# A change to a kernel

A Trainium2 kernel in raw Bass. Each change is traced through the code before it is run; then its result is given, and at the end why.

## The inputs

From the reference program:

~~~python
kernel_name = 'mk_xattn_ffn_d2_seqx_r8_b5cb1b'
~~~

The reference program's inputs, by name, type and shape:

~~~text
x: float32 [4, 512, 128]
ctx_1024: float32 [4, 77, 128]
mask_Bx1xSxS2_ik1: int32 [4, 1, 512, 77]
L0_xattn_W_q: float32 [128, 128]
L0_xattn_b_q: float32 [128]
L0_xattn_W_k: float32 [128, 128]
L0_xattn_b_k: float32 [128]
L0_xattn_W_v: float32 [128, 128]
L0_xattn_b_v: float32 [128]
L0_xattn_W_o: float32 [128, 128]
L0_xattn_b_o: float32 [128]
L0_ffn_ln1_g: float32 [128]
L0_ffn_ln1_b: float32 [128]
L0_ffn_ln2_g: float32 [128]
L0_ffn_ln2_b: float32 [128]
L0_ffn_wq: float32 [128, 128]
L0_ffn_bq: float32 [128]
L0_ffn_wk: float32 [128, 128]
L0_ffn_bk: float32 [128]
L0_ffn_wv: float32 [128, 128]
L0_ffn_bv: float32 [128]
L0_ffn_wo: float32 [128, 128]
L0_ffn_bo: float32 [128]
L0_ffn_gate_w: float32 [128, 8]
L0_ffn_gate_b: float32 [8]
L0_ffn_w1: float32 [8, 128, 512]
L0_ffn_b1: float32 [8, 512]
L0_ffn_w2: float32 [8, 512, 128]
L0_ffn_b2: float32 [8, 128]
L1_xattn_Wq: float32 [128, 128]
L1_xattn_bq: float32 [128]
L1_xattn_Wkv: float32 [128, 256]
L1_xattn_bkv: float32 [256]
L1_xattn_Wo: float32 [128, 128]
L1_xattn_bo: float32 [128]
L1_ffn_w_router: float32 [128]
L1_ffn_W1: float32 [128, 512]
L1_ffn_b1: float32 [512]
L1_ffn_W2: float32 [512, 128]
L1_ffn_b2: float32 [128]
~~~

## The kernel

This version passes the check below. Parts that the changes do not touch are left out, as marked.

~~~python
from contextlib import ExitStack
import concourse.bass as bass
from concourse import mybir
F32 = mybir.dt.float32
BF16 = mybir.dt.bfloat16
I32 = mybir.dt.int32
ALU = mybir.AluOpType
ACT = mybir.ActivationFunctionType
AX = mybir.AxisListType
B, S, D, SC = 4, 512, 128, 77
H = 16
DK = D // H
P = 128
NT = S // P
G, HG = 4, 4
NE, F = 8, 512
NF = F // P
TOPK = S // 2
EPS = 1e-5
PROD = 9 * DK
ALIBI = 6
CORNER = S - (S - SC) - 1
BIG = 2.0 ** 60
QSCALE = DK ** -0.5
MAXROW = P - 3
SCP = 96
W_NAMES = ["q0", "k0", "v0", "o0", "q1", "k1", "v1", "o1", "q2", "k2", "v2", "o2"]
C_NAMES = ["bq0", "bk0", "bq1", "bk1", "bq2", "bk2", "g1", "c1", "g2", "c2"]
R_NAMES = ["bv0", "bo0", "bv1", "bo1", "bv2", "bo2", "fb2", "router"]
RING = 3
NPROBS = [8, 4]
LEAD = 8
KINDS = {
    "load": (None, [("sp", 2.0)], []),
    "ctx": ("act_took", [("pe", 0.2), ("act", 0.3)], ["load"]),
    "mask": ("act_took", [("dve", 0.4), ("pe", 0.4), ("act", 0.5)], ["load"]),
    "z": ("act_took", [("pe", 0.9), ("act", 0.5)], ["norm"]),
    "q": ("act_took", [("pe", 1.0), ("act", 0.5)], ["z"]),
    "k": ("act_took", [("pe", 1.0), ("act", 0.5)], ["z"]),
    "rows": ("act_took", [("pe", 0.5), ("act", 0.5), ("dma", 2.5)], ["parts"]),
    "o": ("act_took", [("pe", 0.9), ("act", 0.5)], ["heads"]),
    "hot": ("act_took", [("pe", 0.5), ("act", 0.5)], ["logit"]),
    "ctxkv": ("dve_took", [("pe", 0.4), ("dve", 0.4)], ["ctx"]),
    "v": ("dve_took", [("pe", 0.9), ("dve", 0.9)], ["z"]),
    "heads": ("dve_took", [("pe", 0.9), ("dve", 0.5)], ["strips"]),
    "attn": ("dve_took", [("pe", 0.9), ("dve", 0.6)], ["o"]),
    "logit": ("dve_took", [("pe", 0.4), ("dve", 1.0)], ["z"]),
    "bias": ("dve_took", [("pe", 0.4), ("dve", 0.6)], ["hot"]),
    "rank": ("dve_took", [("pe", 0.9), ("dve", 6.0)], ["score"]),
    "max": ("max_taken", [("pe", 0.25), ("dve", 0.6)], ["split", "ctxsplit"]),
    "exp": ("probs", [("pe", 0.25), ("act", 0.48)], ["rows"]),
    "up": ("mid", [("pe", 0.9), ("act", 0.6)], ["z"]),
    "fup": ("mid", [("pe", 0.9), ("act", 0.6)], ["z"]),
    "split": (None, [("dve", 2.2), ("dma", 8.0)], ["q", "k"]),
    "ctxsplit": (None, [("dve", 0.8), ("dma", 8.0)], ["ctxkv"]),
    "parts": (None, [("dve", 0.6)], ["max"]),
    "pv": (None, [("pe", 0.8)], ["exp"]),
    "strips": (None, [("act", 0.5)], ["pv"]),
    "stats": (None, [("dve", 1.9), ("pool", 1.0)], ["attn", "acc", "load", "norm"]),
    "norm": (None, [("dve", 0.9)], ["stats"]),
    "residual": (None, [("pool", 1.0)], []),
    "base": (None, [("dve", 0.6)], []),
    "down": (None, [("pe", 0.9)], ["up", "fup"]),
    "acc": (None, [("dve", 1.0)], ["down"]),
    "score": (None, [("dve", 2.0), ("act", 1.5)], ["norm"]),
    "sum": (None, [("dve", 1.2)], ["down", "score"]),
    "out": (None, [("dve", 1.1)], ["sum"]),
}
USES_RING = {k for k, kind in KINDS.items() if kind[0]}
class Step:
    def __init__(self, st, kind, a=0, x=0):
        self.st, self.kind, self.a, self.x = st, kind, a, x
        self.n, self.bank, self.freed = 0, None, None
def attention_steps(st, a):
    steps, groups = [], G
    per = HG * NT if a == 1 else NT
    exps = HG * NT if a == 1 else HG
    emitted = 0
    def add(kind, x=0):
        steps.append(Step(st, kind, a, x))
    def take(n):
        nonlocal emitted
        for _ in range(n):
            if emitted < groups * per:
                add("max", emitted)
            emitted += 1
            if a == 1:
                if emitted % per == 0 and emitted <= groups * per:
                    add("parts", emitted // per - 1)
                if emitted % per == 3 and per < emitted < (groups + 1) * per:
                    add("rows", emitted // per - 1)
    if a == 1:
        take(per + LEAD)
    else:
        take(groups * per)
        add("parts")
        add("rows")
    total = groups * exps
    for e in range(total + 12):
        if e < total:
            add("exp", e)
            if a == 1:
                take(1)
        if e >= 5 and (e - 5) % HG == 0 and (e - 5) // HG < total // HG:
            k = (e - 5) // HG
            add("pv", k)
            if (k + 1) % (exps // HG) == 0:
                add("strips", (k + 1) // (exps // HG) - 1)
        if e >= exps + 4 and (e - exps - 4) % exps == 3 and (e - exps - 4) // exps < groups:
            add("heads", (e - exps - 4) // exps)
    have = {s.x for s in steps if s.kind == "heads"}
    for g in range(groups):
        if g not in have:
            add("heads", g)
    add("o")
    add("attn")
    return steps
def stream_steps(st):
    steps = []
    def add(kind, a=0, x=0):
        steps.append(Step(st, kind, a, x))
    if st == 0:
        add("load")
        add("ctx")
        add("mask")
        add("ctxkv")
        add("stats", 0)
        add("ctxsplit")
        add("norm", 0)
        add("residual", 0)
        add("z", 0)
        add("q", 0)
        add("split", 0, 0)
        steps += attention_steps(0, 0)
        add("stats", 1)
        add("norm", 1)
        add("stats", 2)
        add("residual", 1)
        add("norm", 2)
        add("z", 1)
        add("q", 1)
        add("k", 1)
        add("v", 1)
        add("split", 1, 0)
        add("split", 1, 1)
        steps += attention_steps(0, 1)
    else:
        add("load")
        add("stats", 0)
        add("base")
        add("norm", 0)
        add("z", 0)
        add("ctx")
        add("logit")
        add("up", 0, (0, 0))
        add("up", 0, (0, 1))
        add("hot")
        add("ctxkv")
        add("bias")
        add("ctxsplit")
        tiles = [(e, f) for e in range(NE) for f in range(NF)]
        for n, (e, f) in enumerate(tiles):
            if n + 2 < len(tiles):
                add("up", 0, tiles[n + 2])
            add("down", 0, (e, f))
            if f == NF - 1:
                add("acc", 0, e)
        add("stats", 1)
        add("residual", 2)
        add("norm", 1)
        add("z", 2)
        add("q", 2)
        add("split", 2, 0)
        steps += attention_steps(1, 2)
        add("stats", 2)
        add("norm", 2)
        add("z", 3)
        add("score")
        add("fup", 0, 0)
        add("fup", 0, 1)
        add("rank")
        for f in range(NF):
            if f + 2 < NF:
                add("fup", 0, f + 2)
            add("down", 1, (0, f))
        add("sum")
        add("out")
    seen = {}
    for s in steps:
        key = KINDS[s.kind][0] or s.kind
        s.n = seen.get(key, 0)
        seen[key] = s.n + 1
    ring = [s for s in steps if s.kind in USES_RING]
    for u, s in enumerate(ring):
        s.bank = u % RING
        if u >= RING:
            before = ring[u - RING]
            s.freed = (KINDS[before.kind][0], before.n + 1)
        else:
            before = [b for v, b in enumerate(ring) if v % RING == s.bank][-1]
            s.freed = (KINDS[before.kind][0], 0)
    return steps, seen
STEPS, TOTAL = zip(*[stream_steps(st) for st in range(2)])
def merged():
    free = {}
    done = [{}, {}]
    bank_free = [{}, {}]
    at, order = [0, 0], []
    starts = {}
    def start(q):
        ready = [done[q.st].get(k, 0.0) for k in KINDS[q.kind][2]]
        if q.kind == "exp" and q.a == 1:
            ready = [starts.get(("rows", q.x // (HG * NT)), 0.0)]
        if q.bank is not None:
            ready.append(bank_free[q.st].get(q.bank, 0.0))
        engine = KINDS[q.kind][1][0][0]
        return max([free.get(engine, 0.0)] + ready)
    while any(at[st] < len(STEPS[st]) for st in range(2)):
        ways = [(start(STEPS[st][at[st]]), at[st] / len(STEPS[st]), st) for st in range(2) if at[st] < len(STEPS[st])]
        when, _, st = min(ways)
        q = STEPS[st][at[st]]
        at[st] += 1
        order.append(q)
        for engine, us in KINDS[q.kind][1]:
            when = when if engine == "dma" else max(when, free.get(engine, 0.0))
            when += us
            if engine != "dma":
                free[engine] = when
        done[st][q.kind] = when
        if q.kind == "rows" and q.a == 1:
            starts["rows", q.x] = when
        if q.bank is not None:
            bank_free[st][q.bank] = when
    return order
def find(st, kind, a=None, x=None):
    return next(s for s in STEPS[st] if s.kind == kind and a in (None, s.a) and x in (None, s.x))
def build(nc, t):
    ctx = ExitStack()
    def sb(name, shape, dt=F32):
        return ctx.enter_context(nc.sbuf_tensor(name, shape, dt))
    def bank(name):
        return ctx.enter_context(nc.psum_tensor(name, [P, 512], F32))
    def sem(name):
        return ctx.enter_context(nc.semaphore(name))
    with ctx:
        w_sb = sb("w_sb", [P, len(W_NAMES), D])
        W = {n: w_sb[:, k, :] for k, n in enumerate(W_NAMES)}
        c_sb = sb("c_sb", [P, len(C_NAMES)])
        C = {n: c_sb[:, k:k + 1] for k, n in enumerate(C_NAMES)}
        qbias = sb("qbias", [P, 3])
        r_sb = sb("r_sb", [P, len(R_NAMES), D])
        R = {n: r_sb[:, k, :] for k, n in enumerate(R_NAMES)}
        gate_w = sb("gate_w", [P, NE])
        gate_b = sb("gate_b", [P, NE])
        w1 = sb("w1", [P, NE, F])
        b1 = sb("b1", [P, NE, NF])
        w2 = sb("w2", [P, NE, NF, D])
        b2 = sb("b2", [NE, D])
        fw1 = sb("fw1", [P, F])
        fb1 = sb("fb1", [P, NF])
        fw2 = sb("fw2", [P, NF, D])
        ident = sb("ident", [P, P])
        identb = sb("identb", [P, P], BF16)
        eye4 = sb("eye4", [SC, HG, SC], BF16)
        lower = sb("lower", [P, P])
        falling = sb("falling", [P, NE])
        halfneg = sb("halfneg", [P, NT])
        slopes = sb("slopes", [SC, 3, H, SC], BF16)
        corner = sb("corner", [SC, P], BF16)
        x0 = sb("x0", [P, NT, D])
        x1 = sb("x1", [P, NT, D])
        u1 = sb("u1", [P, NT, D])
        y = sb("y", [P, NT, D])
        x2 = sb("x2", [P, NT, D])
        x3 = sb("x3", [P, NT, D])
        mask_in = sb("mask_in", [P, NT, SC], I32)
        mask_neg = sb("mask_neg", [P, NT, SC], BF16)
        maskT = sb("maskT", [SCP, S], BF16)
        logit = sb("logit", [P, NT, NE])
        top = sb("top", [P, NT])
        hot = sb("hot", [P, NT, NE])
        pick = sb("pick", [P, NT, NE])
        hotT = sb("hotT", [NE, S])
        score = sb("score", [P, NT])
        junk = sb("junk", [P, S])
        counts = sb("counts", [P, NT, 3])
        rank = sb("rank", [P, NT])
        esig = sb("esig", [P, NT])
        weight = sb("weight", [P, NT])
        kp = sb("kp", [P, 3, S], BF16)
        qst01 = sb("qst01", [P, H, S], BF16)
        qst = [qst01, qst01, sb("qst2", [P, H, S], BF16)]
        kst = [sb("kst0", [P, H, SCP], BF16), sb("kst1", [P, H, S], BF16), sb("kst2", [P, H, SCP], BF16)]
        vx = [sb("vx0", [SCP, 1, H, 32]), sb("vx1", [P, NT, H, 32]), sb("vx2", [SCP, 1, H, 32])]
        class Stream:
            def __init__(self, st):
                def own(name, shape, dt=F32):
                    return sb(f"{name}_{st}", shape, dt)
                self.z = own("z", [P, NT, D])
                self.zT = own("zT", [P, S])
                self.res = own("res", [P, NT, D])
                self.stats = own("stats", [P, NT, 6])
                self.meanvar = own("meanvar", [P, NT, 2])
                self.vareps = own("vareps", [P, NT])
                self.rstd = own("rstd", [P, NT])
                self.lin = own("lin", [P, S])
                self.rest = own("rest", [P, S])
                self.qp = own("qp", [P, 3, S], BF16)
                self.ctx_in = own("ctx_in", [SC, D])
                self.ctxT = own("ctxT", [P, SC])
                self.kc = own("kc", [P, SC])
                self.kcr = own("kcr", [P, SC])
                self.kcp = own("kcp", [P, 3, SC], BF16)
                self.negmax = own("negmax", [P, NT, H])
                self.negrest = own("negrest", [P, NT, H])
                self.negp = own("negp", [P, NT, 3, H], BF16)
                self.mT = own("mT", [3 * H, S], BF16)
                self.probs = own("probs", [P, NPROBS[st], S])
                self.strips = self.lin
                self.rden = own("rden", [P, NT, HG])
                self.ring = [bank(f"ring{st}_{k}") for k in range(RING)]
                self.acc = bank(f"acc{st}")
        streams = [Stream(0), Stream(1)]
        mid = streams[1].probs
        counted = {
            "sync": "x_loaded ctx_loaded mask_loaded kctx_filled q_filled k_filled rows_filled stored",
            "tensor": "for_act for_dve max_scores scores for_mid pv_done down_done",
            "scalar": "act_took probs mid strips_ready sig_ready",
            "vector": "dve_took max_taken mask_num var_ready z_ready split_done kctx_parts kctx_lin max_parts "
                      "base_ready acc_done score_ready weight_ready summed out_ready",
            "gpsimd": "rstd_ready res_ready",
        }
        batch_counts = [{
            "x_loaded": 16 * (1 - st), "ctx_loaded": 16, "mask_loaded": 16 * (1 - st), "kctx_filled": 16 * 9,
            "stored": 16 * st, "q_filled": 16 * 9 * (2 - st), "k_filled": 16 * 9 * (1 - st),
            "rows_filled": 16 * sum(q.kind == "rows" for q in STEPS[st]),
            "for_act": TOTAL[st]["act_took"], "for_dve": TOTAL[st]["dve_took"], "max_scores": TOTAL[st]["max_taken"],
            "scores": TOTAL[st]["probs"], "for_mid": TOTAL[st].get("mid", 0), "pv_done": TOTAL[st]["pv"],
            "down_done": TOTAL[st].get("down", 0), "strips_ready": G * (2 - st), "sig_ready": st,
            "mask_num": 1 - st, "var_ready": 3, "z_ready": 3, "split_done": TOTAL[st]["split"], "kctx_parts": 1,
            "kctx_lin": 1, "max_parts": TOTAL[st]["parts"], "base_ready": st, "acc_done": NE * st,
            "score_ready": st, "weight_ready": st, "summed": st, "out_ready": st,
            "rstd_ready": 3, "res_ready": TOTAL[st]["residual"],
            "act_took": TOTAL[st]["act_took"], "dve_took": TOTAL[st]["dve_took"], "max_taken": TOTAL[st]["max_taken"],
            "probs": TOTAL[st]["probs"], "mid": TOTAL[st].get("mid", 0),
        } for st in range(2)]
        signals = [{n: sem(f"{n}_{st}") for names in counted.values() for n in names.split()} for st in range(2)]
        sig0, sig1 = signals
        per_batch = {signals[st][n]: count for st in range(2) for n, count in batch_counts[st].items()}
        consts, consts2, ones, ones1, cleared, cleared1, padded, pool_chain, qbias_ready, dma_order = (
            sem(n) for n in ("consts", "consts2", "ones", "ones1", "cleared", "cleared1", "padded", "pool_chain",
                             "qbias_ready", "dma_order"))
        chains = [sem(f"dve_chain{k}") for k in range(3)]
        def start_at_one(eng, name):
            for st in range(2):
                for n in counted[name].split():
                    eng.sem_inc(signals[st][n], 1)
        def counter(eng):
            def at(semaphore, b, count):
                per = per_batch[semaphore]
                if isinstance(b, int):
                    return per * b + (1 + count)
                value = eng.alloc_register()
                eng.reg_add(value, eng.to_reg(per * b), 1 + count)
                return value
            return at
        def run(eng, body):
            for q in STEPS[0]:
                body(0, q, 0)
            with eng.Fori(0, B - 1) as j:
                for q in merged():
                    body(j + 1 if q.st == 0 else j, q, 1)
            for q in STEPS[1]:
                body(B - 1, q, 2)
        N_CONST, N_CONST2 = 7, 16
        block = ctx.enter_context(nc.Block())
        @block.sync
        def _(sp):
            start_at_one(sp, "sync")
            def constants():
                for dst, name in [(ident, "ident"), (halfneg, "halfneg"), (c_sb, "c"), (w_sb, "w"),
                                  (identb, "identb"), (eye4, "eye4")]:
                    sp.dma_start(dst[:], t[name]).then_inc(consts, 16)
                sp.dma_start(r_sb[:], t["r"].partition_broadcast(P)).then_inc(consts, 16)
                sp.wait_ge(cleared, 3)
                sp.dma_start(kst[0][MAXROW:P, :, 0:SC], t["kones"][:, :, 0:SC]).then_inc(ones, 16)
            def constants_of_later_steps():
                sp.wait_ge(cleared1, 3)
                sp.dma_start(kst[1][MAXROW:P], t["kones"]).then_inc(ones1, 16)
                sp.dma_start(kst[2][PROD:PROD + ALIBI, :, 0:SC], t["kalibi"]).then_inc(consts2, 16)
                sp.dma_start(kst[2][MAXROW:P, :, 0:SC], t["kones"][:, :, 0:SC]).then_inc(consts2, 16)
                sp.dma_start(qst[2][PROD:PROD + ALIBI], t["qalibi"]).then_inc(consts2, 16)
                sp.dma_start(gate_b[:], t["gate_b"].partition_broadcast(P)).then_inc(consts2, 16)
                for dst, name in [(slopes, "slopes"), (corner, "corner"), (fb1, "fb1"), (b1, "b1"), (b2, "b2"),
                                  (gate_w, "gate_w"), (lower, "lower"), (falling, "falling"), (w1, "w1"), (w2, "w2"),
                                  (fw1, "fw1"), (fw2, "fw2")]:
                    sp.dma_start(dst[:], t[name]).then_inc(consts2, 16)
            def spread(dst, parts, width, filled, is_query):
                for i3 in range(3):
                    for j3 in range(3):
                        row = (i3 * 3 + j3) * DK
                        to = dst[row:row + DK, :, 0:width]
                        sp.dma_start(to.rearrange("d h t -> d (h t)") if width == S else to,
                                     parts[:, i3 if is_query else j3, :]).then_inc(filled, 16)
            at = counter(sp)
            def body(b, q, section):
                st, v, sig = q.st, streams[q.st], signals[q.st]
                if q.kind == "load":
                    took = at(sig["for_act"], b, 0)
                    if st == 0:
                        masked, added = at(sig["mask_num"], b, 0), at(sig["res_ready"], b, 0)
                        sp.wait_ge(sig["mask_num"], masked)
                        sp.wait_ge(sig["res_ready"], added)
                    sp.wait_ge(sig["for_act"], took)
                    sp.sem_inc(dma_order, 1)
                    if st == 0:
                        sp.dma_start(x0[:], t["x"][bass.ds(b, 1)].rearrange("o (t p) d -> p (o t) d", p=P))\
                            .then_inc(sig0["x_loaded"], 16)
                    sp.dma_start(v.ctx_in[:], t["ctx"][bass.ds(b, 1)].rearrange("o k d -> (o k) d"))\
                        .then_inc(sig["ctx_loaded"], 16)
                    if st == 0:
                        sp.dma_start(mask_in[:], t["mask"][bass.ds(b, 1)].rearrange("o e (t p) k -> p (o e t) k", p=P))\
                            .then_inc(sig0["mask_loaded"], 16)
                    if section == 0:
                        constants()
                elif q.kind == "ctxsplit":
                    sp.wait_ge(sig["kctx_parts"], at(sig["kctx_parts"], b, 1))
                    spread(kst[2 * st], v.kcp, SC, sig["kctx_filled"], False)
                elif q.kind == "split":
# ... lines 430 to 432 left out
                    else:
                        spread(kst[1], kp, S, sig["k_filled"], False)
                elif q.kind == "rows":
                    nh, h0 = (HG, q.x * HG) if q.a == 1 else (H, 0)
                    sp.wait_ge(sig["act_took"], at(sig["act_took"], b, q.n + 1))
                    sp.dma_start(qst[q.a][MAXROW:P, h0:h0 + nh].rearrange("p h t -> p (h t)"),
                                 v.mT[0:3 * nh, :]).then_inc(sig["rows_filled"], 16)
                    if section == 0 and q.a == 0:
                        constants_of_later_steps()
                elif q.kind == "out":
# ... lines 443 to 449 left out
        def _(pool):
# ... lines 451 to 458 left out
            def body(b, q, section):
# ... lines 460 to 464 left out
                elif q.kind == "residual":
# ... lines 466 to 475 left out
                    nc.gpsimd.tensor_tensor(v.res[:], x[:], R[f"bo{q.a}"].unsqueeze(1).to_broadcast([P, NT, D]),
                                            ALU.add)\
                        .then_inc(sig["res_ready"], 1)
                    if section == 0 and q.a == 0:
                        pool.wait_ge(sig0["res_ready"], 1 + 1)
                        for k, clear in enumerate((kst[1][P // 2:P], kst[2][:], qst[2][P // 2:P])):
                            if k:
                                pool.wait_ge(cleared1, k)
# ... lines 484 to 487 left out
        def _(act):
# ... lines 489 to 493 left out
            def body(b, q, _):
                st, v, sig = q.st, streams[q.st], signals[q.st]
                if KINDS[q.kind][0] == "act_took":
                    src = v.ring[q.bank]
                    src_b = src[:, 0:256].bitcast(BF16)
# ... lines 499 to 501 left out
                    elif q.kind == "mask":
                        ins = nc.scalar.activation(maskT[0:SC], src_b[0:SC, :], ACT.Copy)
                    elif q.kind == "z" and (st, q.a) in ((0, 1), (1, 0)):
                        g, c = ("g1", "c1") if st == 0 else ("g2", "c2")
                        ins = nc.scalar.activation(v.zT[:], src[:], ACT.Identity, bias=C[c], scale=C[g])
                    elif q.kind in ("z", "o"):
                        ins = nc.scalar.activation(v.zT[:], src[:], ACT.Copy)
                    elif q.kind in ("q", "k"):
# ... lines 510 to 513 left out
                        else:
                            ins = nc.scalar.activation(v.lin[:], src[:], ACT.Identity, bias=C["bk1"])
                    elif q.kind == "rows":
                        nh = HG if q.a == 1 else H
                        rows = find(st, "parts", q.a, q.x).n
                        act.wait_ge(sig["rows_filled"], at(sig["rows_filled"], b, 16 * rows))
                        ins = nc.scalar.activation(v.mT[0:3 * nh, :], src_b[0:3 * nh, :], ACT.Copy)
                    elif q.kind == "hot":
                        ins = nc.scalar.activation(hotT[:], src[0:NE, :], ACT.Copy)
                    ins.then_inc(sig["act_took"], 1)
                elif q.kind == "exp":
                    rows = P if q.a == 1 else SCP
                    act.wait_ge(sig["scores"], at(sig["scores"], b, q.n + 1))
                    act.wait_ge(sig["pv_done"], at(sig["pv_done"], b, max(q.n - NPROBS[st] + HG, 0) // HG))
                    nc.scalar.activation(v.probs[0:rows, q.n % NPROBS[st]], v.ring[q.bank][0:rows, :], ACT.Exp)\
                        .then_inc(sig["probs"], 1)
                elif q.kind == "strips":
                    groups = G * (q.a if st == 0 else 0) + q.x
                    last = find(st, "pv", q.a, (q.x + 1) * (NT if q.a == 1 else 1) - 1)
                    act.wait_ge(sig["pv_done"], at(sig["pv_done"], b, last.n + 1))
                    before = [s for s in STEPS[st] if s.kind == "heads"]
                    act.wait_ge(sig["for_dve"], at(sig["for_dve"], b, before[groups - 1].n + 1 if groups else 0))
                    nc.scalar.activation(v.strips[:], v.acc[:], ACT.Copy).then_inc(sig["strips_ready"], 1)
                elif q.kind == "up":
                    act.wait_ge(sig["for_mid"], at(sig["for_mid"], b, q.n + 1))
                    act.wait_ge(sig1["down_done"], at(sig1["down_done"], b, max(q.n - NF + 1, 0)))
                    e, f = q.x
                    nc.scalar.activation(mid[:, f], v.ring[q.bank][:], ACT.Relu, bias=b1[:, e, f:f + 1])\
                        .then_inc(sig["mid"], 1)
                elif q.kind == "fup":
                    act.wait_ge(sig["for_mid"], at(sig["for_mid"], b, q.n + 1))
                    nc.scalar.activation(mid[:, q.x], v.ring[q.bank][:], ACT.Gelu_apprx_tanh, bias=fb1[:, q.x:q.x + 1])\
# ... lines 546 to 551 left out
        def _(pe):
# ... lines 553 to 557 left out
            def transposes(dst, src, eye):
                for k in range(NT):
                    ins = nc.tensor.transpose(dst[:, k * P:(k + 1) * P], src(k), eye)
                return ins
            at = counter(pe)
            def body(b, q, section):
                st, v, sig = q.st, streams[q.st], signals[q.st]
                if st == 1 and not waited[0]:
                    waited[0] = True
                    pe.wait_ge(consts2, 16 * N_CONST2)
# ... lines 568 to 580 left out
                elif q.kind == "mask":
                    pe.wait_ge(sig0["mask_num"], at(sig0["mask_num"], b, 1))
                    transposes(dst_b[0:SC], lambda k: mask_neg[:, k, :], identb[:]).then_inc(sig["for_act"], 1)
                elif q.kind == "z":
                    norm = [[0, 2], [0, None, 1, 2]][st][a]
                    pe.wait_ge(sig["z_ready"], at(sig["z_ready"], b, norm + 1))
                    transposes(dst, lambda k: v.z[:, k, :], ident[:]).then_inc(sig["for_act"], 1)
                elif q.kind in ("q", "k"):
                    pe.wait_ge(sig["act_took"], at(sig["act_took"], b, find(st, "z", a).n + 1))
                    nc.tensor.matmul(dst[:], W[f"{q.kind}{a}"], v.zT[:], start=True, stop=True)\
                        .then_inc(sig["for_act"], 1)
                elif q.kind == "v":
# ... lines 593 to 595 left out
                    ins.then_inc(sig["for_dve"], 1)
                elif q.kind == "max":
                    if section == 0 and x == 0:
                        pe.wait_ge([ones, ones1][a], 16)
                    if x == 0:
# ... lines 601 to 607 left out
                    else:
# ... lines 609 to 621 left out
                        for c in range(HG):
                            h = g * HG + c
                            ins = nc.tensor.matmul(dst[:, c * SC:(c + 1) * SC], qst[a][0:MAXROW, h, k * P:(k + 1) * P],
                                                   kst[a][0:MAXROW, h, 0:SC], start=first and c == 0, stop=True,
                                                   skip_group_check=True)
                    ins.then_inc(sig["max_scores"], 1)
                elif q.kind == "rows":
                    nh = HG if a == 1 else H
                    pe.wait_ge(sig["max_parts"], at(sig["max_parts"], b, find(st, "parts", a, x).n + 1))
                    for k in range(NT):
                        cols = v.negp[:, k].rearrange("p a h -> p (a h)")
                        for r0 in range(0, 3 * nh, 32):
                            r1 = min(3 * nh, r0 + 32)
                            ins = nc.tensor.transpose(dst_b[r0:r1, k * P:(k + 1) * P], cols[:, r0:r1], identb[:])
                    ins.then_inc(sig["for_act"], 1)
                elif q.kind == "exp":
                    if a == 1:
                        g, k, c = x // (HG * NT), x % (HG * NT) // HG, x % HG
# ... lines 640 to 657 left out
                    ins.then_inc(sig["scores"], 1)
                elif q.kind == "pv":
                    pe.wait_ge(sig["probs"], at(sig["probs"], b, HG * (q.n + 1)))
                    g, k = divmod(x, NT) if a == 1 else (x, 0)
# ... lines 662 to 669 left out
                    for c in range(HG):
                        ins = nc.tensor.matmul(v.acc[32 * c:32 * c + 32, :], vx[a][:, k, g * HG + c, :],
                                               v.probs[0:m, (HG * q.n + c) % NPROBS[st], :], start=k == 0,
                                               stop=(k == NT - 1 or a != 1))
                    ins.then_inc(sig["pv_done"], 1)
                elif q.kind == "heads":
                    pe.wait_ge(sig["strips_ready"], at(sig["strips_ready"], b, G * (a if st == 0 else 0) + x + 1))
                    transposes(dst, lambda k: v.strips[:, k * P:(k + 1) * P], ident[:])\
                        .then_inc(sig["for_dve"], 1)
                elif q.kind == "o":
                    pe.wait_ge(sig["dve_took"], at(sig["dve_took"], b, find(st, "heads", a, G - 1).n + 1))
                    transposes(dst, lambda k: v.z[:, k, :], ident[:]).then_inc(sig["for_act"], 1)
                elif q.kind == "attn":
                    pe.wait_ge(sig["act_took"], at(sig["act_took"], b, find(st, "o", a).n + 1))
# ... lines 684 to 693 left out
                elif q.kind == "hot":
                    pe.wait_ge(sig1["dve_took"], at(sig1["dve_took"], b, find(1, "logit").n + 1))
                    transposes(dst[0:NE], lambda k: hot[:, k, :], ident[:]).then_inc(sig1["for_act"], 1)
                elif q.kind == "bias":
                    pe.wait_ge(sig1["act_took"], at(sig1["act_took"], b, find(1, "hot").n + 1))
# ... lines 699 to 701 left out
                    ins.then_inc(sig1["for_dve"], 1)
                elif q.kind in ("up", "fup"):
                    if q.kind == "up":
                        e, f = x
                        weights = w1[:, e, f * P:(f + 1) * P]
# ... lines 707 to 710 left out
                    nc.tensor.matmul(dst[:], weights, v.zT[:], start=True, stop=True).then_inc(sig1["for_mid"], 1)
                elif q.kind == "down":
                    e, f = x
                    pe.wait_ge(sig1["mid"], at(sig1["mid"], b, q.n + 1))
                    if f == 0:
                        if a == 0 and e == 0:
                            pe.wait_ge(sig1["summed"], at(sig1["summed"], b, 0))
                        elif a == 0:
# ... lines 719 to 722 left out
                    for k in range(NT):
                        ins = nc.tensor.matmul(v.acc[:, k * P:(k + 1) * P], mid[:, f, k * P:(k + 1) * P], weights,
                                               start=(f == 0 and k == 0), stop=(f == NF - 1), skip_group_check=True)
                    ins.then_inc(sig1["down_done"], 1)
                elif q.kind == "rank":
                    pe.wait_ge(sig1["score_ready"], at(sig1["score_ready"], b, 1))
                    transposes(dst, lambda k: score[:, k:k + 1].to_broadcast([P, P]), ident[:])\
                        .then_inc(sig1["for_dve"], 1)
            run(pe, body)
        @block.vector
        def _(dve):
# ... lines 734 to 745 left out
            LINKS = 91
            at = counter(dve)
            def body(b, q, section):
                st, v, sig = q.st, streams[q.st], signals[q.st]
                if st == 1 and not waited[0]:
                    waited[0] = True
                    dve.wait_ge(consts2, 16 * N_CONST2)
                def link(ins):
                    links[section] += 1
                    ins.then_inc(chains[section], 1)
                    turn = (b - 1 if st == 0 else b) if section == 1 else 0
                    dve.wait_ge(chains[section], LINKS * turn + links[section])
                def split(parts, src, rest):
                    link(nc.vector.tensor_copy(parts(0), src))
                    link(nc.vector.tensor_tensor(rest, src, parts(0), ALU.subtract))
                    link(nc.vector.tensor_copy(parts(1), rest))
                    return nc.vector.tensor_tensor(parts(2), rest, parts(1), ALU.subtract)
                a, x = q.a, q.x
                src = v.ring[q.bank] if q.bank is not None else None
                if KINDS[q.kind][0] == "dve_took":
                    dve.wait_ge(sig["for_dve"], at(sig["for_dve"], b, q.n + 1))
                if q.kind == "mask":
# ... lines 768 to 779 left out
                elif q.kind == "ctxsplit":
                    dve.wait_ge(sig["kctx_lin"], at(sig["kctx_lin"], b, 1))
                    dve.wait_ge(sig["kctx_filled"], at(sig["kctx_filled"], b, 0))
                    split(lambda p3: v.kcp[:, p3], v.kc[:], v.kcr[:]).then_inc(sig["kctx_parts"], 1)
                elif q.kind == "stats":
                    xin = [[x0, x1, u1], [y, x2, x3]][st][a]
# ... lines 786 to 813 left out
                elif q.kind == "split":
# ... lines 815 to 820 left out
                    parts = v.qp if x == 0 else kp
                    split(lambda p3: parts[:, p3, :], v.lin[:], v.rest[:]).then_inc(sig["split_done"], 1)
                elif q.kind == "v":
                    for k in range(NT):
# ... lines 825 to 827 left out
                    ins.then_inc(sig["dve_took"], 1)
                elif q.kind == "max":
                    dve.wait_ge(sig["max_scores"], at(sig["max_scores"], b, q.n + 1))
                    if a == 1:
                        h, k = divmod(x, NT)
                        if x % (HG * NT) == 0:
                            dve.wait_ge(sig["max_parts"], at(sig["max_parts"], b, find(st, "parts", 1, h // HG).n))
                        nc.vector.tensor_reduce(v.negmax[:, k, h % HG:h % HG + 1], src[:], AX.X, ALU.max,
                                                negate=True).then_inc(sig["max_taken"], 1)
                    else:
# ... lines 838 to 840 left out
                        nc.vector.tensor_reduce(v.negmax[:, k, g * HG:(g + 1) * HG],
                                                src[:, 0:HG * SC].rearrange("p (h k) -> p h k", k=SC),
                                                AX.X, ALU.max, negate=True).then_inc(sig["max_taken"], 1)
                elif q.kind == "parts":
                    nh = HG if a == 1 else H
                    last = find(st, "max", a, (HG * NT * (x + 1) if a == 1 else G * NT) - 1)
                    dve.wait_ge(sig["max_taken"], at(sig["max_taken"], b, last.n + 1))
                    before = [s for s in STEPS[st] if s.kind == "rows"]
                    dve.wait_ge(sig["for_act"], at(sig["for_act"], b, before[q.n - 1].n + 1 if q.n else 0))
                    parts = v.negp[:].rearrange("p k a h -> p k (a h)")[:, :, 0:3 * nh]\
                        .rearrange("p k (a h) -> p k a h", a=3)
                    split(lambda p3: parts[:, :, p3, :], v.negmax[:, :, 0:nh], v.negrest[:, :, 0:nh])\
                        .then_inc(sig["max_parts"], 1)
                elif q.kind == "heads":
                    dve.wait_ge(sig["dve_took"], at(sig["dve_took"], b, q.n))
                    view = src[:].rearrange("p (t c j) -> p t c j", t=NT, j=32)
# ... lines 857 to 861 left out
                elif q.kind == "attn":
                    dve.wait_ge(sig["res_ready"], at(sig["res_ready"], b, find(st, "residual", a).n + 1))
                    dst = [x1, y, x3][a]
                    if st == 0 and section:
                        dve.wait_ge(sig1["base_ready"], at(sig1["base_ready"], b - 1, 1))
                        dve.wait_ge(sig1["z_ready"], at(sig1["z_ready"], b - 1, 1))
# ... lines 868 to 874 left out
                elif q.kind == "logit":
                    link(nc.vector.tensor_tensor(logit[:], src[:, 0:NT * NE].rearrange("p (t e) -> p t e", e=NE),
                                                 gate_b[:].unsqueeze(1).to_broadcast([P, NT, NE]), ALU.add))
                    link(nc.vector.tensor_reduce(top[:], logit[:], AX.X, ALU.max))
                    link(nc.vector.tensor_tensor(pick[:], logit[:], top[:].unsqueeze(2).to_broadcast([P, NT, NE]),
                                                 ALU.is_equal))
                    link(nc.vector.tensor_tensor(pick[:], pick[:],
                                                 falling[:].unsqueeze(1).to_broadcast([P, NT, NE]), ALU.mult))
                    link(nc.vector.tensor_reduce(top[:], pick[:], AX.X, ALU.max))
                    nc.vector.tensor_tensor(hot[:], falling[:].unsqueeze(1).to_broadcast([P, NT, NE]),
                                            top[:].unsqueeze(2).to_broadcast([P, NT, NE]), ALU.is_equal)\
                        .then_inc(sig1["dve_took"], 1)
                elif q.kind == "bias":
                    dve.wait_ge(sig1["base_ready"], at(sig1["base_ready"], b, 1))
                    nc.vector.tensor_tensor(x2[:], x2[:], src[:].rearrange("p (t d) -> p t d", d=D), ALU.add)\
                        .then_inc(sig1["dve_took"], 1)
                elif q.kind == "acc":
                    dve.wait_ge(sig1["down_done"], at(sig1["down_done"], b, NF * (x + 1)))
                    if x:
# ... lines 894 to 896 left out
                    for k in range(NT):
                        ins = nc.vector.scalar_tensor_tensor(
                            out=x2[:, k, :], in0=v.acc[:, k * P:(k + 1) * P], scalar=hot[:, k, x:x + 1],
                            in1=x2[:, k, :], op0=ALU.mult, op1=ALU.add)
                    ins.then_inc(sig1["acc_done"], 1)
# ... lines 902 to 923 left out
                elif q.kind == "sum":
# ... lines 925 to 933 left out
                    nc.vector.tensor_tensor(junk[:].rearrange("p (t d) -> p t d", d=D),
                                            v.acc[:].rearrange("p (t d) -> p t d", d=D),
                                            R["fb2"].unsqueeze(1).to_broadcast([P, NT, D]), ALU.add)\
                        .then_inc(sig1["summed"], 1)
# ... lines 938 to 947 left out
def shape_constants():
    import numpy as np
    bf = np.dtype("bfloat16")
    def parts(a):
        out, rest = [], a.astype(np.float32)
        for _ in range(3):
            p = rest.astype(bf)
            out.append(p)
            rest = rest - p.astype(np.float32)
        return out
    slope = np.array([2.0 ** (-8.0 * (h + 1) / H) for h in range(H)], np.float32)
    eye = np.eye(SC, dtype=np.float32)
# ... lines 960 to 964 left out
    return {
# ... lines 966 to 972 left out
        "falling": np.tile(np.arange(NE, 0, -1).astype(np.float32), (P, 1)),
# ... lines 974 to 978 left out
def kernel(**inputs):
# ... lines 980 to 1007 left out
    tensors = {k: nc.dram_tensor(f"in_{k}", v.shape, mybir.dt.from_np(v.dtype), kind="ExternalInput").ap()
               for k, v in arrays.items()}
    tensors["out"] = nc.dram_tensor("out_dram", (B, S, D), F32, kind="ExternalOutput").ap()
    build(nc, tensors)
    result = run_bass_kernel_spmd(nc, [{f"in_{k}": v for k, v in arrays.items()}], core_ids=[0])
    return result.results[0]["out_dram"]
~~~

## The check

Each version is built for the chip and then run in the instruction-level simulator with its race detector on. The run must end, and the outputs must be finite and agree with the reference within bounds. A version can fail by a data race, a semaphore race, a deadlock, NaN or inf, wrong values, a read of memory that it has not written, or a refusal by the build. The simulator fills memory that was never written with NaN and refuses most reads of bytes that still belong to an earlier tile.

## Change 1, to the kernel above

~~~diff
--- before.py
+++ after.py
@@ -66,6 +66,8 @@
     "sum": (None, [("dve", 1.2)], ["down", "score"]),
     "out": (None, [("dve", 1.1)], ["sum"]),
 }
+HOP = 0.1
+BIAS = [0.0, 0.0]
 USES_RING = {k for k, kind in KINDS.items() if kind[0]}
 class Step:
     def __init__(self, st, kind, a=0, x=0):
@@ -205,30 +207,33 @@
     free = {}
     done = [{}, {}]
     bank_free = [{}, {}]
-    at, order = [0, 0], []
-    starts = {}
+    taken, order = [0, 0], []
     def start(q):
-        ready = [done[q.st].get(k, 0.0) for k in KINDS[q.kind][2]]
-        if q.kind == "exp" and q.a == 1:
-            ready = [starts.get(("rows", q.x // (HG * NT)), 0.0)]
+        seen = done[q.st]
+        ready = [seen[k][-1] for k in KINDS[q.kind][2] if k in seen]
+        if q.kind == "exp":
+            ready = [seen["rows"][-1 if q.a != 1 else (0 if q.st else 1) + q.x // (HG * NT)]]
+        elif q.kind == "pv":
+            ready = [seen["exp"][HG * (q.n + 1) - 1]]
+        elif q.kind == "down":
+            ready = [(seen["up"] + seen.get("fup", []))[q.n]]
+            if q.x[1] == 0 and q.x[0]:
+                ready.append(seen["acc"][q.x[0] - 1])
         if q.bank is not None:
             ready.append(bank_free[q.st].get(q.bank, 0.0))
-        engine = KINDS[q.kind][1][0][0]
-        return max([free.get(engine, 0.0)] + ready)
-    while any(at[st] < len(STEPS[st]) for st in range(2)):
-        ways = [(start(STEPS[st][at[st]]), at[st] / len(STEPS[st]), st) for st in range(2) if at[st] < len(STEPS[st])]
-        when, _, st = min(ways)
-        q = STEPS[st][at[st]]
-        at[st] += 1
+        return max([free.get(KINDS[q.kind][1][0][0], 0.0)] + [r + HOP for r in ready])
+    while any(taken[st] < len(STEPS[st]) for st in range(2)):
+        ways = [(start(q), BIAS[st] * taken[st] / len(STEPS[st]), st, q) for st in range(2)
+                for q in STEPS[st][taken[st]:taken[st] + 1]]
+        when, _, st, q = min(ways, key=lambda way: (way[0] + way[1], way[2]))
+        taken[st] += 1
         order.append(q)
-        for engine, us in KINDS[q.kind][1]:
-            when = when if engine == "dma" else max(when, free.get(engine, 0.0))
+        for k, (engine, us) in enumerate(KINDS[q.kind][1]):
+            when = when if engine == "dma" else max(when + HOP * (k > 0), free.get(engine, 0.0))
             when += us
             if engine != "dma":
                 free[engine] = when
-        done[st][q.kind] = when
-        if q.kind == "rows" and q.a == 1:
-            starts["rows", q.x] = when
+        done[st].setdefault(q.kind, []).append(when)
         if q.bank is not None:
             bank_free[st][q.bank] = when
     return order
~~~

### Trace

1. The diff, hunk by hunk.
 - Hunk 1 adds `HOP = 0.1` and `BIAS = [0.0, 0.0]`, Python numbers only.
 - Hunk 2 rewrites `merged()`. `at` becomes `taken`, and `done[st][kind]` becomes a list of finish times. `start` gets special cases for `exp`, `pv` and `down`, and every ready time gets `HOP`. The tie-break changes to `(way[0] + way[1], way[2])`.
 - No buffer, bank, semaphore or shape is named. The result is the interleaving of `STEPS[0]` and `STEPS[1]` inside `Fori(0, B - 1)`, on every engine. `STEPS`, `TOTAL`, `s.n`, `s.bank` and `s.freed` come from `stream_steps`, which is untouched.

2. Does an `exp` lookup index out of range? `start` is called for the next step of a stream only, so all earlier steps of that stream are in `seen`.
 - Stream 0, a=0: `add("rows")` comes before the exp loop, so `seen["rows"][-1]` exists.
 - Stream 0, a=1: per = 16, and `take(24)` adds rows 0 when `emitted` reaches 19. After that `emitted` is 25 + e. Rows 1 comes at 35 (e = 10), before exp 16. Rows 2 comes at 51 (e = 26), before exp 32. Rows 3 comes at 67 (e = 42, below 80), before exp 48.
 - The index is `1 + q.x // 16`, where entry 0 is the rows of a=0, so entries 1 to 4 are present in time.
 - Stream 1 has a=2 and uses index -1, with rows already added.

3. Does the `pv` lookup hold? It reads `seen["exp"][4*(n+1)-1]`.
 - In a=0, pv k is added at e = 5 + 4k, when 6 + 4k exps exist (capped at 16). k = 0 needs entry 3 of 6, and k = 3 at e = 17 needs entry 15 of 16.
 - In a=1, n starts at 4, so entry 19 is needed first, with 16 + 6 = 22 present. The last pv has n = 19 and needs entry 79 of 16 + 64 = 80.
 - Stream 1 has 16 exps and 4 pvs, the same as a=0. Nothing is missing.

4. Does the `down` lookup hold? It concatenates up and fup and indexes by `q.n`.
 - Down n=0 comes after ups 0, 1 and 2. Down n=31 needs up 31, which was added at n=29.
 - The ffn downs have n = 32..35 and x = (0, f). Fup 0 and 1 come before down 32, and fup 3 is added before down n=33. Index 35 is the fourth fup.
 - For x = (e, 0) with e > 0, `seen["acc"][e-1]` was added after down (e-1, 3). For the ffn downs `q.x[0]` is 0, so the acc branch is skipped.
 - For x of other kinds, `q.x[1]` is not evaluated. These lookups close.

5. Does the merge end, with every step once and in stream order? Each pass takes exactly one step of a stream through the one-element slice `STEPS[st][taken[st]:taken[st]+1]`, and an exhausted stream gives an empty slice. The key is (float, stream number), so Step objects are never compared. The list comprehension reads `st` and `q` in its own scope, and the unpacking sets both afterwards.

6. Do all engines see the same order? `run` calls `merged()` once per engine. All its state is local and the floats are deterministic, so the five lists are identical.

7. Can the new order deadlock? A wait is unsatisfiable only if it needs a step placed later in the merged order. Waits inside one stream keep their relative order. The printed wait of stream 0 on stream 1 is in `attn`: `dve.wait_ge(sig1["base_ready"], at(..., b - 1, 1))` and the same for `z_ready`. Stream 0 carries batch j+1 and stream 1 batch j, so base and norm 0 of stream 1 must precede both `attn` steps of stream 0 in this iteration.
 - At time 0 both loads start at 0.0, and the tie goes to stream 0. SP is free at 2.0.
 - Stream 0's ctx is ready at 2.0 + 0.1 = 2.1 and stream 1's load at 2.0, so stream 1's load comes second and ends at 4.0. Stats of stream 1 becomes ready at 4.1, base has no dependency, and norm follows stats.
 - Stream 0 must first run `split` at 2.2 + 8.0 µs of modelled time, 16 max steps, rows, exps, heads and o before attn 0. Its max step waits for split's finish time, past 10. Stream 1's stats, base and norm take about 4.4 µs of DVE and Pool time from 4.1, competing with a few short stream 0 steps.
 They land well before attn 0, so DVE does not wait on its own later instruction.

8. Does stream 1 wait for something of stream 0 in the same iteration? It reads `y` of batch j, which stream 0 wrote in section 0 or in the previous iteration, so that is earlier in any interleaving. The stats wait itself is in left-out lines. The adjacency "attn of batch 0, then stream 1's steps" already exists at the section boundary, so the interleaving creates no new kind of neighbour.

9. Is `y` overwritten while still read? Attn 1 of batch j+1 writes it. Stats 0 of stream 1 precedes base on DVE, `base_ready` covers base, and `z_ready` count 1 covers norm 0. These are counts, not positions, so the overwrite is ordered under any merge.

10. Do the shared chain values depend on the order? `link` does `links[section] += 1`, increments `chains[section]` and waits for `LINKS * turn + links[section]`. There are 91 links per iteration, fixed by the set of steps, and `turn` is j for both streams (b-1 for stream 0, b for stream 1). Each wait follows its increment immediately, so a permuted merge renumbers both alike. The Pool chain is in left-out lines.

11. Which other memory do the streams share? Ring banks, `acc`, `lin`, `probs`, `mT` and `negp` are per `Stream`. `mid = streams[1].probs` is used only by stream 1. `qst01`, `kp`, `kst0` and `kst1` belong to stream 0, and `qst2` and `kst2` to stream 1. There are 3 + 3 rings and 2 accumulators, or 8 banks, each in one stream. A PSUM collision between streams is impossible, and within one stream `freed` counts the bank's previous user.

12. Does a DMA semaphore get mixed? The nine spread DMAs add 144 to a per-stream `filled`, and rows add 16 each to a per-stream `rows_filled` that is awaited before `mT` is rewritten. Interleaving does not put two streams on one counter. The only printed increment of `dma_order` is one per load, from SP.

13. Weighing. The change permutes independent streams identically on all engines, and its lookups are in range. The riskiest new placement is stream 0's `attn` against stream 1's base and norm 0, closed by stream 1's load being taken second and by the long split before attn. The forecast is a pass, with a small residue for hidden cross-stream lines.

Verdict before the run: it passes the check (chance of passing: 90 in 100).

### Result

The version deadlocked.

~~~text
DeadlockException: Deadlock detected!
simulate(): machine quiescent with 7 timeline(s) still parked — deadlock:
  Core 0: PE waits for ACT, ACT waits for PE.
  The program has branches, so an instruction said to be still to come may never run.
  Core 0: PE is stuck at I-4487 (RegisterAlu, just before kernel.py:640): probs_0 (Sem116) is 137 and must be >= 138. ACT I-914 (Activation, kernel.py:533) adds 1 on each pass of its loop, and ACT is stuck in that loop at I-1613; 79 more instructions would add to it.
  Core 0: ACT is stuck at I-1613 (Activation, kernel.py:533): pv_done_1 (Sem150) is 2 and must be >= 3. PE I-4367 (Matmult, kernel.py:676) adds 1 on each pass of its loop, and PE is stuck in that loop at I-4487; 7 more instructions would add to it.
  Core 0: SP is stuck at I-296 (DMACopy, kernel.py:443): act_took_0 (Sem115) is 27 and must be >= 28. ACT I-772 (Activation, kernel.py:506) adds 1 on each pass of its loop, and ACT is stuck in that loop at I-1613; 13 more instructions would add to it.
  Core 0: PL is stuck at I-433 (TensorTensor, kernel.py:468): var_ready_1 (Sem160) is 3 and must be >= 4. DVE I-5932 (TensorScalarPtr, kernel.py:809) adds 1 on each pass of its loop, and DVE is stuck in that loop at I-6873; 5 more instructions would add to it.
  Core 0: DVE is stuck at I-6873 (RegisterAlu, just before kernel.py:862): for_dve_1 (Sem146) is 4 and must be >= 5. PE I-2871 (Matmult, kernel.py:696) adds 1 on each pass of its loop, and PE is stuck in that loop at I-4487; 17 more instructions would add to it.
~~~

## Trying a fix

PE's `rows` 3 of stream 0 needs `probs_0` at 138 = 80 + 1 + 57, the bank of `exp` x=40. ACT stands earlier, at stream 1's `exp` 8, which needs `pv_done_1` at 3, so `pv` 1. `attention_steps` adds that `pv` only after `exp` 9. The rewritten selection in `merged()` lets stream 0 steps between them on PE, closing a cycle. With `NPROBS[1]` = 4, stream 1's `exp` needs its `pv` placed first. The same slip stands at `strips` g+1 (e = 9+4g), which waits for `heads` g (e = 11+4g), in a=0 and a=2. Each wait must name an earlier step. Mending `attention_steps` supplies that for these waits under any merge and keeps the new scheduler; a=1 already has it.

~~~diff
--- before.py
+++ after.py
@@ -99,4 +99,5 @@
         add("rows")
     total = groups * exps
+    lag, drain = (5, exps + 7) if a == 1 else (3, exps + 2)
     for e in range(total + 12):
         if e < total:
@@ -104,11 +105,11 @@
             if a == 1:
                 take(1)
-        if e >= 5 and (e - 5) % HG == 0 and (e - 5) // HG < total // HG:
-            k = (e - 5) // HG
+        if e >= lag and (e - lag) % HG == 0 and (e - lag) // HG < total // HG:
+            k = (e - lag) // HG
             add("pv", k)
             if (k + 1) % (exps // HG) == 0:
                 add("strips", (k + 1) // (exps // HG) - 1)
-        if e >= exps + 4 and (e - exps - 4) % exps == 3 and (e - exps - 4) // exps < groups:
-            add("heads", (e - exps - 4) // exps)
+        if e >= drain and (e - drain) % exps == 0 and (e - drain) // exps < groups:
+            add("heads", (e - drain) // exps)
     have = {s.x for s in steps if s.kind == "heads"}
     for g in range(groups):
~~~

For a=0 and a=2, `pv` k and `strips` k now follow `exp` 4k+3, and `heads` k follows `exp` 4k+6, before `strips` k+1. The printed attention waits then look backward in the order. The `pv` lookup of `merged()` still finds entry 4k+3, a=1 keeps its positions, and totals and the 91 links are unchanged. Ring banks are renumbered together with `freed`. The remaining risk is a forward or cross-stream wait in left-out lines. Chance of passing: 82 in 100.

The patched version passed the check.

The run confirms that the reordered step list ends the deadlock; it was not run on a chip. The cure gives up PE's issuing `exp` 4k+4 and 4k+5 before `pv` k. Stream 0's a=0 did not need that move: `NPROBS[0]` is 8. No run tested the `heads` move alone. "Each wait must name an earlier step" is too strong: holding stream 0 back in `merged()` would also do. The code of the bank wait in `rows` is in left-out lines; the reported wait for `probs_0` at 138 and the printed rule for `freed` agree on it.

## Why change 1 failed

The rule, from the printed waits and step lists: a wait on a later step of its own stream is safe only if PE can reach that step without needing what the waiting engine has queued behind it. Before the change only the old merge order ensured this. A chip would hang too: the Trainium skill's page on debugging hangs names unsatisfiable waits, and its PSUM page calls ScalarE's queue strict FIFO.

The trace in hindsight. Step 7 went wrong. It stated the right test, a wait on a step placed later in the merged order, then dismissed the dangerous case with "Waits inside one stream keep their relative order". That assumed that each stream's own waits point backwards. The first counterexample is early: with `NPROBS[1]` = 4, exp 4 waits for pv 0, which stood after exp 5. Alone, stream 1 survives because PE can still issue those exps with three ring banks.

Step 7 then checked only the wait in `attn` between streams. Step 8's closing claim that "the interleaving creates no new kind of neighbour" is false: it looked only at `y`, while the merge can put stream 0 steps between an exp of stream 1 and the pv it waits for. Step 11 looked for shared memory, but the streams also share the ACT and PE queues, which suffices for this cycle. For the same reason step 13 was wrong to call the streams independent and to name `attn` as the riskiest placement.

Step 3 checked that the `pv` lookups exist, not that the model's `exp` start includes the pv wait; it does not, before or after the change. The strips wait on `for_dve` was not visited either. The lookup arithmetic of steps 2 to 4 recounts correctly.

To carry over. When a change reorders the interleaving of two streams on shared in-order engines, list every wait whose producer stands later in its own stream's step list, and check which of the other stream's steps can now fall between the two.
